# A change to a kernel

A Trainium2 kernel in raw Bass. Each change is traced through the code before it is run; then its result is given, and at the end why.

## The inputs

The reference program's inputs, by name, type and shape:

~~~text
x: float32 [2, 1024, 256]
cond_1024: float32 [2, 256]
L0_cond_Wx: float32 [256, 256]
L0_cond_Wh: float32 [256, 256]
L0_cond_b: float32 [256]
L1_cond_Wx: float32 [256, 1024]
L1_cond_Wh: float32 [256, 1024]
L1_cond_b: float32 [1024]
L2_cond_Wx: float32 [256, 256]
L2_cond_Wh: float32 [256, 256]
L2_cond_b: float32 [256]
L3_cond_Wx: float32 [256, 1024]
L3_cond_Wh: float32 [256, 1024]
L3_cond_b: float32 [1024]
~~~

## The kernel

This version passes the check below.

~~~python
from contextlib import ExitStack
import numpy as np
import concourse.bass as bass
from concourse import mybir
F32 = mybir.dt.float32
F16 = mybir.dt.float16
BF16 = mybir.dt.bfloat16
I32 = mybir.dt.int32
ALU = mybir.AluOpType
TANH = mybir.ActivationFunctionType.Tanh
COPY = mybir.ActivationFunctionType.Copy
AX = mybir.AxisListType
P = 128
B, T, D = 2, 1024, 256
KT = D // P
CH = 16
NCH = T // CH
BODY = 2 * CH
NL = 4
IS_LSTM = [False, True, False, True]
LAG = [0, 28, 48, 76]
RNN_PHASE = LAG[0] % CH
LSTM_PHASE = LAG[1] % CH
STREAMS = [(0, 1), (2, 3)]
STEPS = LAG[3] + T
LOOP_FROM = 3 * BODY
LOOP_TO = T - BODY
HSCALE = 2.0 ** 14
TOP = 2.0 ** 14
LEAST_MAX = 2.0 ** -20
EXPONENT_BITS = 0x7F800000
GATES = [4 * KT if lstm else KT for lstm in IS_LSTM]
TILE0 = [0, GATES[0], GATES[0] + GATES[1], GATES[0] + GATES[1] + GATES[2]]
NT = sum(GATES)
CRIT = [0, 1, 2, 3, 6, 7]
OGATE = [4, 5]
RNN_TILES = [0, 1]
SIGMOID_COLS = 3 * D
BANK = 512
COLS = 2 * B
CRIT_STEP = len(CRIT) * COLS
REST_STEP = KT * COLS
CRIT_BANK = [[0, 1], [2, 3]]
O_BANK = [4, 6]
R_BANK = [7, 5]
REST_REGION = CH * REST_STEP
def bias_patterns():
    out = np.zeros((3, 32, NT, CH * B), np.float32)
    for tile in range(NT):
        out[:, tile, tile] = 1.0
    return out.reshape(96, -1)
def build(nc, x, cond, wx, wh, bias, pattern, half, out):
    ctx = ExitStack()
    with ctx:
        def sb(name, shape, dt=F32):
            return ctx.enter_context(nc.sbuf_tensor(name, shape, dt))
        def sem(name):
            return ctx.enter_context(nc.semaphore(name))
        wh_f = sb("wh_f", [P, KT, NT * P])
        wx_f = sb("wx_f", [P, KT, NT * P])
        wh_p = sb("wh_p", [P, 2, KT, NT * P], F16)
        cond_f = sb("cond_f", [P, KT, B])
        bias_f = sb("bias_f", [96, P])
        bias_r = sb("bias_r", [96, 2, P])
        bias_s = sb("bias_s", [96, 3, P], BF16)
        bias_p = sb("bias_p", [96, P], BF16)
        patt = sb("patt", [96, NT, CH * B], BF16)
        half_c = sb("half_c", [96, 1])
        largest = sb("largest", [P, 3])
        largest_all = sb("largest_all", [P, 3])
        power = sb("power", [P, 3])
        x_w = sb("x_w", [P, 1])
        total = sb("total", [P, 1])
        inv = sb("inv", [P, 2])
        wh_scale = sb("wh_scale", [P, 1])
        wx_scale = sb("wx_scale", [P, 1])
        b_scale = sb("b_scale", [P, 1])
        z_scale = sb("z_scale", [P, 1])
        up = sb("up", [P, KT * CH * B])
        down = sb("down", [P, KT * CH * B])
        xsplit = sb("xsplit", [P, KT, CH * B])
        x_all = sb("x_all", [P, T * KT * B])
        wx_p = sb("wx_p", [P, 2, KT, NT * P], F16)
        xtmp = [sb(f"xtmp{l}", [P, KT, CH * B]) for l in range(NL)]
        x_p = [sb(f"x_p{l}", [P, 2, KT, 2, CH * B], F16) for l in range(NL)]
        xs = [sb(f"x{l}", [P, 2, KT, CH * B]) for l in range(NL + 1)]
        x_out = sb("x_out", [P, 2, KT * CH * B])
        zr = [sb(f"zr{g}", [P, 2 * KT * B]) for g in range(2)]
        gates = [sb(f"gates{g}", [P, 16]) for g in range(2)]
        rest = [sb(f"rest{g}", [P, 12]) for g in range(2)]
        mult = [sb(f"mult{g}", [P, 8]) for g in range(2)]
        prod = [sb(f"prod{g}", [P, 8]) for g in range(2)]
        hist = [sb(f"hist{g}", [P, 2, BODY, KT, B]) for g in range(2)]
        h_p = [sb(f"h_p{g}", [P, 2, KT, 2, B], F16) for g in range(2)]
        ps = ctx.enter_context(nc.psum_tensor("ps", [P, 8 * BANK], F32))
        wh_loaded = sem("wh_loaded")
        wx_loaded = sem("wx_loaded")
        x_loaded = sem("x_loaded")
        small_loaded = sem("small_loaded")
        consts_set = sem("consts_set")
        largest_found = sem("largest_found")
        largest_shared = sem("largest_shared")
        prep_chain = sem("prep_chain")
        pool_chain = sem("pool_chain")
        scales_set = sem("scales_set")
        weights_split = sem("weights_split")
        weights0_scaled = sem("weights0_scaled")
        weights0_high = sem("weights0_high")
        weights0_split = sem("weights0_split")
        bias_cleared = sem("bias_cleared")
        bias_split = sem("bias_split")
        out_stored = sem("out_stored")
        x_ready = [sem(f"x_ready{l}") for l in range(NL + 1)]
        out_ready = sem("out_ready")
        x_tmp_ready = [sem(f"x_tmp_ready{l}") for l in range(NL)]
        x_split = [sem(f"x_split{l}") for l in range(NL)]
        projected = [sem(f"projected{l}") for l in range(NL)]
        crit_done = [sem(f"crit_done{g}") for g in range(2)]
        rest_done = [sem(f"rest_done{g}") for g in range(2)]
        zc_ready = [sem(f"zc_ready{g}") for g in range(2)]
        zr_ready = [sem(f"zr_ready{g}") for g in range(2)]
        gates_ready = [sem(f"gates_ready{g}") for g in range(2)]
        rest_ready = [sem(f"rest_ready{g}") for g in range(2)]
        prod_ready = [sem(f"prod_ready{g}") for g in range(2)]
        cell_ready = [sem(f"cell_ready{g}") for g in range(2)]
        o_ready = [sem(f"o_ready{g}") for g in range(2)]
        tanh_c_ready = [sem(f"tanh_c_ready{g}") for g in range(2)]
        hist_ready = [sem(f"hist_ready{g}") for g in range(2)]
        h_ready = [sem(f"h_ready{g}") for g in range(2)]
        block = ctx.enter_context(nc.Block())
        def works(layer, s):
            return LAG[layer] <= s < LAG[layer] + T
        def stream_works(g, s):
            return any(works(l, s) for l in STREAMS[g])
        def rest_start(g):
            return LAG[STREAMS[g][0]]
        def crit_start(g):
            return LAG[STREAMS[g][1]]
        def all_steps(eng, body, first=0, last=STEPS):
            for s in range(first, LOOP_FROM):
                body(0, s, False)
            with eng.Fori(LOOP_FROM, LOOP_TO - BODY + 1, BODY) as base:
                for j in range(BODY):
                    body(base, j, True)
            for s in range(LOOP_TO, last):
                body(0, s, False)
        def time_of(base, j, steady):
            return LOOP_FROM + j if steady else j
        def lstm_window(s):
            return (s - LSTM_PHASE) // CH
        def crit_columns(g, s):
            w = lstm_window(s)
            return CRIT_BANK[g][w % 2] * BANK + (s - LSTM_PHASE) % CH * CRIT_STEP
        def o_columns(g, s):
            w = lstm_window(s)
            return O_BANK[w % 2] * BANK + g * REST_REGION + (s - LSTM_PHASE) % CH * REST_STEP
        def r_columns(g, s):
            return R_BANK[s // CH % 2] * BANK + g * REST_REGION + s % CH * REST_STEP
        def zc_view(g, s):
            c = CRIT_BANK[g][lstm_window(s) % 2] * BANK + CH * CRIT_STEP
            return ps[:, c:c + len(CRIT) * B]
        @block.sync
        def _(sp):
            for l in (0, 1):
                sp.dma_start(wh_f[:, :, TILE0[l] * P:(TILE0[l] + GATES[l]) * P],
                             wh[l].rearrange("(k p) n -> p k n", p=P)).then_inc(wh_loaded, 16)
                sp.dma_start(wx_f[:, :, TILE0[l] * P:(TILE0[l] + GATES[l]) * P],
                             wx[l].rearrange("(k p) n -> p k n", p=P)).then_inc(wx_loaded, 16)
            sp.dma_start(cond_f[:, :, :], cond).then_inc(small_loaded, 16)
            sp.dma_start(patt[:, :, :], pattern.rearrange("p (m c) -> p m c", m=NT)).then_inc(small_loaded, 16)
            sp.dma_start(half_c[:, :], half).then_inc(small_loaded, 16)
            sp.dma_start(x_all[:, :], x).then_inc(x_loaded, 16)
            def body(base, j, steady):
                s = time_of(base, j, steady)
                if s % CH == LSTM_PHASE + 1 and s >= LAG[3] + CH:
                    t = j - 1 - LAG[3]
                    p = (s - 1 - LAG[3]) // CH % 2
                    sp.wait_ge(out_ready, base + t)
                    sp.dma_start(out[:, bass.ds((base + (t - CH)) * (KT * B), CH * KT * B)],
                                 x_out[:, 1 - p, :]).then_inc(out_stored, 16)
            all_steps(sp, body, last=STEPS + 2)
            sp.wait_ge(out_stored, 16 * NCH)
        @block.gpsimd
        def _(pool):
            nc.gpsimd.memset(up[:, :], HSCALE).then_inc(consts_set, 1)
            nc.gpsimd.memset(down[:, :], 1.0 / HSCALE).then_inc(consts_set, 1)
            pool.wait_ge(largest_found, 3)
            nc.gpsimd.partition_all_reduce(largest_all[:, :], largest[:, :], P, bass.bass_isa.ReduceOp.max)\
                .then_inc(largest_shared, 1)
            pool.wait_ge(consts_set, 2)
            def flat(a, l, p):
                return a[l][:, p, :, :].rearrange("p k c -> p (k c)")
            def split_x(l, base, done, s_done):
                p = (s_done // CH - 1) % 2
                if s_done > CH:
                    pool.wait_ge(x_split[l], base + (done - CH))
                if s_done > BODY:
                    pool.wait_ge(projected[l], base + (done - BODY))
                pool.wait_ge(x_ready[l], base + done)
                nc.gpsimd.tensor_tensor(x_p[l][:, p, :, 0, :], xs[l][:, p, :, :], xsplit[:, :, :], ALU.mult)
                nc.gpsimd.tensor_tensor(xtmp[l][:, :, :], xs[l][:, p, :, :], xsplit[:, :, :], ALU.mult)\
                    .then_inc(x_tmp_ready[l], CH)
                pool.wait_ge(x_tmp_ready[l], base + done)
                nc.gpsimd.tensor_tensor(x_p[l][:, p, :, 1, :], xtmp[l][:, :, :], x_p[l][:, p, :, 0, :],
                                        ALU.subtract).then_inc(x_split[l], CH)
            def take_x(base, j, s):
                p = s // CH % 2
                if s >= BODY:
                    pool.wait_ge(x_ready[1], base + (j - CH))
                    pool.wait_ge(x_split[0], base + (j - CH))
                nc.gpsimd.tensor_tensor(flat(xs, 0, p), x_all[:, bass.ds((base + j) * (KT * B), CH * KT * B)],
                                        up[:, :], ALU.mult).then_inc(x_ready[0], CH)
                split_x(0, base, j + CH, s + CH)
            def residual(l, base, j, s):
                g = l // 2
                p = (s - LAG[l] - CH) // CH % 2
                done = j - LAG[l]
                pool.wait_ge(hist_ready[g], base + (j - rest_start(g)))
                if l < NL - 1:
                    if s - LAG[l] > BODY:
                        pool.wait_ge(x_ready[l + 2], base + (done - BODY))
                        pool.wait_ge(x_split[l + 1], base + (done - BODY))
                elif s - LAG[l] > CH:
                    pool.wait_ge(out_ready, base + (done - CH))
                slot = (s - CH) % BODY
                first = min(CH, BODY - slot)
                dst = xs[l + 1][:, p, :, :].rearrange("p k (t b) -> p t k b", b=B)
                src = xs[l][:, p, :, :].rearrange("p k (t b) -> p t k b", b=B)
                for a, z in ((0, first), (first, CH)):
                    if a < z:
                        at = (slot + a) % BODY
                        nc.gpsimd.tensor_tensor(dst[:, a:z], src[:, a:z],
                                                hist[g][:, l % 2, at:at + z - a, :, :], ALU.add)\
                            .then_inc(x_ready[l + 1], z - a)
                if l < NL - 1:
                    split_x(l + 1, base, done, s - LAG[l])
                if l == NL - 1:
                    pool.wait_ge(x_ready[NL], base + done)
                    if s - LAG[l] > CH:
                        pool.wait_ge(out_stored, base + (done - CH))
                    nc.gpsimd.tensor_tensor(x_out[:, p, :], flat(xs, NL, p), down[:, :], ALU.mult)\
                        .then_inc(out_ready, CH)
            pool.wait_ge(scales_set, 1)
            nc.gpsimd.tensor_scalar(xsplit[:, :, :].rearrange("p k c -> p (k c)"), up[:, :],
                                    inv[:, 1:2], TOP / HSCALE ** 2, ALU.mult, ALU.mult).then_inc(pool_chain, 1)
            pool.wait_ge(pool_chain, 1)
            pool.wait_ge(x_loaded, 16)
            take_x(0, 0, 0)
            chain = [1]
            for l in (1, 2, 3):
                for w, parts, w_scale in ((wx_f, wx_p, wx_scale), (wh_f, wh_p, wh_scale)):
                    c, z = TILE0[l] * P, (TILE0[l] + GATES[l]) * P
                    mid = c + SIGMOID_COLS if IS_LSTM[l] else c
                    for a, b, f in ((c, mid, 0.5), (mid, z, 1.0)):
                        if a < b:
                            for to in (parts[:, 0, :, a:b], w[:, :, a:b]):
                                last = nc.gpsimd.tensor_scalar(to, w[:, :, a:b], w_scale[:, :], f,
                                                               ALU.mult, ALU.mult)
                    last.then_inc(pool_chain, 1)
                    chain[0] += 1
                    pool.wait_ge(pool_chain, chain[0])
                    nc.gpsimd.tensor_tensor(parts[:, 1, :, c:z], w[:, :, c:z], parts[:, 0, :, c:z],
                                            ALU.subtract).then_inc(weights_split, 1)
                if l == 1:
                    take_x(0, CH, CH)
            def body(base, j, steady):
                s = time_of(base, j, steady)
                if s % CH == RNN_PHASE:
                    for l in (0, 2):
                        if steady or LAG[l] + CH <= s <= LAG[l] + T:
                            residual(l, base, j, s)
                if s % CH == 4 and s >= CH and (steady or s - 4 + CH < T):
                    take_x(base, j - 4 + CH, s - 4 + CH)
                if s % CH == LSTM_PHASE:
                    for l in (1, 3):
                        if steady or LAG[l] + CH <= s <= LAG[l] + T:
                            residual(l, base, j, s)
            all_steps(pool, body, last=STEPS + 1)
        @block.scalar
        def _(act):
            for l in (2, 3):
                act.dma_start(wh_f[:, :, TILE0[l] * P:(TILE0[l] + GATES[l]) * P],
                              wh[l].rearrange("(k p) n -> p k n", p=P)).then_inc(wh_loaded, 16)
            act.wait_ge(bias_cleared, 1)
            for q in range(3):
                for l in range(NL):
                    act.dma_start(bias_f[32 * q + TILE0[l]:32 * q + TILE0[l] + GATES[l], :],
                                  bias[l].rearrange("(m n) -> m n", n=P)).then_inc(small_loaded, 16)
            for l in (2, 3):
                act.dma_start(wx_f[:, :, TILE0[l] * P:(TILE0[l] + GATES[l]) * P],
                              wx[l].rearrange("(k p) n -> p k n", p=P)).then_inc(wx_loaded, 16)
            act.preload_act_table(TANH)
            act.wait_ge(weights0_scaled, 2)
            cols = slice(TILE0[0] * P, (TILE0[0] + GATES[0]) * P)
            for w, parts in ((wx_f, wx_p), (wh_f, wh_p)):
                nc.scalar.activation(parts[:, 0, :, cols], w[:, :, cols], COPY).then_inc(weights0_high, 1)
            act.wait_ge(scales_set, 1)
            z_factor = act.alloc_register("z_factor")
            act.reg_load(z_factor, z_scale[0:1, 0:1].bitcast(I32))
            def body(base, j, steady):
                s = time_of(base, j, steady)
                for g in range(2):
                    rnn, lstm = (works(l, s) for l in STREAMS[g])
                    if lstm:
                        act.wait_ge(zc_ready[g], base + (j - crit_start(g) + 1))
                        nc.scalar.activation(gates[g][:, 0:12], zc_view(g, s), TANH, scale=z_factor)\
                            .then_inc(gates_ready[g], 1)
                    if rnn or lstm:
                        act.wait_ge(zr_ready[g], base + (j - rest_start(g) + 1))
                        a, z = (0 if lstm else 4), (8 if rnn else 4)
                        nc.scalar.activation(rest[g][:, a:z], zr[g][:, a:z], TANH, scale=z_factor)\
                            .then_inc(rest_ready[g], 1)
                    if lstm:
                        act.wait_ge(cell_ready[g], base + (j - crit_start(g) + 1))
                        nc.scalar.activation(rest[g][:, 8:12], gates[g][:, 12:16], TANH, scale=0.5)\
                            .then_inc(tanh_c_ready[g], 1)
            all_steps(act, body)
        @block.vector
        def _(dve):
            for g in range(2):
                nc.vector.memset(gates[g][:, 12:16], 0.0)
                nc.vector.memset(mult[g][:, 0:4], HSCALE)
            nc.vector.memset(bias_f[:, :], 0.0).then_inc(bias_cleared, 1)
            chain = [0]
            def link(ins):
                chain[0] += 1
                ins.then_inc(prep_chain, 1)
                dve.wait_ge(prep_chain, chain[0])
            for n, (a, loaded, axes, count) in enumerate(((wh_f[:, :, :], wh_loaded, AX.XY, NL),
                                                          (wx_f[:, :, :], wx_loaded, AX.XY, NL),
                                                          (x_all[:, :], x_loaded, AX.X, 1))):
                dve.wait_ge(loaded, 16 * count)
                nc.vector.tensor_reduce(largest[:, n:n + 1], a, axes, ALU.max, apply_absolute_value=True)\
                    .then_inc(largest_found, 1)
            dve.wait_ge(largest_shared, 1)
            link(nc.vector.tensor_scalar(largest_all[:, 2:3], largest_all[:, 2:3], float(NL - 1), None, ALU.add))
            link(nc.vector.tensor_scalar(power[:, :].bitcast(I32), largest_all[:, :].bitcast(I32),
                                         EXPONENT_BITS, None, ALU.bitwise_and))
            link(nc.vector.tensor_tensor(x_w[:, :], power[:, 1:2], power[:, 2:3], ALU.mult))
            link(nc.vector.scalar_tensor_tensor(total[:, :], power[:, 0:1], LEAST_MAX, x_w[:, :], ALU.max, ALU.max))
            nc.vector.reciprocal(inv[:, 0:1], total[:, :])
            link(nc.vector.reciprocal(inv[:, 1:2], power[:, 2:3]))
            nc.vector.tensor_scalar(wh_scale[:, :], inv[:, 0:1], TOP, None, ALU.mult)
            nc.vector.tensor_scalar(wx_scale[:, :], inv[:, 0:1], power[:, 2:3], HSCALE, ALU.mult, ALU.mult)
            nc.vector.tensor_scalar(b_scale[:, :], inv[:, 0:1], TOP * HSCALE, None, ALU.mult)
            last = nc.vector.tensor_scalar(z_scale[:, :], total[:, :], 1.0 / (TOP * HSCALE), None, ALU.mult)
            last.then_inc(scales_set, 1)
            dve.wait_ge(scales_set, 1)
            cols = slice(TILE0[0] * P, (TILE0[0] + GATES[0]) * P)
            for w, w_scale in ((wx_f, wx_scale), (wh_f, wh_scale)):
                nc.vector.tensor_scalar(w[:, :, cols], w[:, :, cols], w_scale[:, :], None, ALU.mult)\
                    .then_inc(weights0_scaled, 1)
            dve.wait_ge(small_loaded, 16 * (3 + 3 * NL))
            link(nc.vector.tensor_scalar(cond_f[:, :, :], cond_f[:, :, :], HSCALE, None, ALU.mult))
            r = [bias_r[:, 0, :], bias_r[:, 1, :]]
            link(nc.vector.tensor_scalar(r[0], bias_f[:, :], b_scale[0:96, :], half_c[:, :],
                                         ALU.mult, ALU.mult))
            for q in range(3):
                link(nc.vector.tensor_copy(bias_s[:, q, :], r[q % 2]))
                if q < 2:
                    link(nc.vector.tensor_tensor(r[1 - q % 2], r[q % 2], bias_s[:, q, :], ALU.subtract))
            for q in range(3):
                rows = slice(32 * q, 32 * q + 32)
                last = nc.vector.tensor_copy(bias_p[rows, :], bias_s[rows, q, :])
            last.then_inc(bias_split, 1)
            for n, (w, parts) in enumerate(((wx_f, wx_p), (wh_f, wh_p))):
                dve.wait_ge(weights0_high, n + 1)
                nc.vector.tensor_tensor(parts[:, 1, :, cols], w[:, :, cols], parts[:, 0, :, cols],
                                        ALU.subtract).then_inc(weights0_split, 1)
            def reduce_crit(g, base, j, s):
                dve.wait_ge(crit_done[g], base + (j - crit_start(g) + 1))
                c = crit_columns(g, s)
                z = ps[:, c:c + CRIT_STEP].rearrange("p (m q b) -> p m b q", q=2, b=B)
                nc.vector.tensor_reduce(zc_view(g, s).rearrange("p (m b) -> p m b", b=B), z, AX.X, ALU.add)\
                    .then_inc(zc_ready[g], 1)
            def reduce_rest(g, base, j, s, rnn, lstm):
                dve.wait_ge(rest_done[g], base + (j - rest_start(g) + 1))
                o, r = o_columns(g, s), r_columns(g, s)
                dst = zr[g][:, :].rearrange("p (l m b) -> p l m b", l=2, b=B)
                z = ps[:, o:o + REST_STEP]
                spans = [(o, 0, 2, r - o)] if rnn and lstm and abs(o - r) < 2 * BANK else \
                    [(o, 0, 1, 1)] * lstm + [(r, 1, 1, 1)] * rnn
                for c, l, n, stride in spans:
                    z = ps[:, c:c + REST_STEP]
                    z = bass.AP(z.tensor, z.offset, [list(z.ap[0]), [stride, n], [COLS, KT], [1, B], [B, 2]])
                    last = nc.vector.tensor_reduce(dst[:, l:l + n], z, AX.X, ALU.add)
                last.then_inc(zr_ready[g], 1)
            def products(g, base, j):
                dve.wait_ge(gates_ready[g], base + (j - crit_start(g) + 1))
                nc.vector.scalar_tensor_tensor(prod[g][:, :], gates[g][:, 0:8], 1.0, gates[g][:, 8:16],
                                               ALU.add, ALU.mult).then_inc(prod_ready[g], 1)
            def cell(g, base, j):
                dve.wait_ge(prod_ready[g], base + (j - crit_start(g) + 1))
                nc.vector.scalar_tensor_tensor(gates[g][:, 12:16], prod[g][:, 4:8], 0.5, prod[g][:, 0:4],
                                               ALU.mult, ALU.add).then_inc(cell_ready[g], 1)
            def o_gate(g, base, j):
                dve.wait_ge(rest_ready[g], base + (j - rest_start(g) + 1))
                nc.vector.tensor_scalar(mult[g][:, 4:8], rest[g][:, 0:4], 1.0, 0.5 * HSCALE,
                                        ALU.add, ALU.mult).then_inc(o_ready[g], 1)
            def h_views(g, s, rnn, lstm):
                lay = slice(0 if rnn else 1, 2 if lstm else 1)
                n = KT * B
                a, z = lay.start * n, lay.stop * n
                ins = (mult[g][:, a:z].rearrange("p (l k b) -> p l k b", k=KT, b=B),
                       rest[g][:, 4 + a:4 + z].rearrange("p (l k b) -> p l k b", k=KT, b=B))
                return ins, hist[g][:, lay, s % BODY, :, :], h_p[g][:, lay, :, 0, :], h_p[g][:, lay, :, 1, :]
            def hidden(g, base, j, s, rnn, lstm):
                if lstm:
                    dve.wait_ge(o_ready[g], base + (j - crit_start(g) + 1))
                    dve.wait_ge(tanh_c_ready[g], base + (j - crit_start(g) + 1))
                else:
                    dve.wait_ge(rest_ready[g], base + (j - rest_start(g) + 1))
                for l in STREAMS[g]:
                    if works(l, s) and (s - LAG[l]) % CH == 0 and s - LAG[l] >= BODY:
                        dve.wait_ge(x_ready[l + 1], base + (j - LAG[l] - CH))
                (m, t), hf, high, _ = h_views(g, s, rnn, lstm)
                nc.vector.tensor_tensor(high, m, t, ALU.mult)
                nc.vector.tensor_tensor(hf, m, t, ALU.mult).then_inc(hist_ready[g], 1)
            def hidden_low(g, base, j, s, rnn, lstm):
                dve.wait_ge(hist_ready[g], base + (j - rest_start(g) + 1))
                _, hf, high, low = h_views(g, s, rnn, lstm)
                nc.vector.tensor_tensor(low, hf, high, ALU.subtract).then_inc(h_ready[g], 1)
            def body(base, j, steady):
                s = time_of(base, j, steady)
                now = [[works(l, s) for l in STREAMS[g]] for g in range(2)]
                before = [works(l, s - 1) for l in STREAMS[1]]
                (rnn_a, lstm_a), (rnn_b, lstm_b) = now
                if any(before):
                    hidden(1, base, j - 1, s - 1, *before)
                if lstm_a:
                    reduce_crit(0, base, j, s)
                if any(before):
                    hidden_low(1, base, j - 1, s - 1, *before)
                if lstm_a:
                    products(0, base, j)
                if rnn_a or lstm_a:
                    reduce_rest(0, base, j, s, rnn_a, lstm_a)
                if lstm_a:
                    cell(0, base, j)
                    o_gate(0, base, j)
                if rnn_a or lstm_a:
                    hidden(0, base, j, s, rnn_a, lstm_a)
                if lstm_b:
                    reduce_crit(1, base, j, s)
                if rnn_a or lstm_a:
                    hidden_low(0, base, j, s, rnn_a, lstm_a)
                if lstm_b:
                    products(1, base, j)
                if rnn_b or lstm_b:
                    reduce_rest(1, base, j, s, rnn_b, lstm_b)
                if lstm_b:
                    cell(1, base, j)
                    o_gate(1, base, j)
            all_steps(dve, body, last=STEPS + 1)
        @block.tensor
        def _(pe):
            def weights(w, l, tile, kt):
                c = (TILE0[l] + tile) * P
                return w[:, kt, c:c + P]
            def recurrent(l, tiles, c, first, base, j, done):
                g, lay = l // 2, l % 2
                for m, tile in enumerate(tiles):
                    for kt in range(KT):
                        if first:
                            last = nc.tensor.matmul(ps[:, c + m * COLS:c + m * COLS + B],
                                                    weights(wh_f, l, tile, kt), cond_f[:, kt, :],
                                                    start=False, stop=True, skip_group_check=True)
                            continue
                        for part in range(2):
                            last = nc.tensor.matmul(ps[:, c + m * COLS:c + (m + 1) * COLS],
                                                    weights(wh_p[:, part], l, tile, kt),
                                                    h_p[g][:, lay, kt, :, :],
                                                    start=False, stop=True, skip_group_check=True)
                if done is not None:
                    last.then_inc(done, 1)
            def chunk_columns(l, tile, s):
                if not IS_LSTM[l]:
                    c, m, step = r_columns(l // 2, s), tile, REST_STEP
                elif tile in CRIT:
                    c, m, step = crit_columns(l // 2, s), CRIT.index(tile), CRIT_STEP
                else:
                    c, m, step = o_columns(l // 2, s), OGATE.index(tile), REST_STEP
                z = ps[:, c:c + CH * step].rearrange("p (t m q b) -> p m q t b", t=CH, q=2, b=B)
                return z[:, m]
            def bias_fill(layers, tiles, s):
                start = True
                for l in layers:
                    if works(l, s):
                        for tile in tiles:
                            nc.tensor.matmul(chunk_columns(l, tile, s)[:, 0], bias_p[:, :],
                                             patt[:, TILE0[l] + tile, :],
                                             start=start, stop=True, skip_group_check=True)
                            start = False
            def project(l, tile, kt, base, j, s, begins, ends):
                if begins:
                    pe.wait_ge(x_split[l], base + (j - LAG[l] + CH))
                p = (s - LAG[l]) // CH % 2
                for part in range(2):
                    mm = nc.tensor.matmul(chunk_columns(l, tile, s), weights(wx_p[:, part], l, tile, kt),
                                          x_p[l][:, p, kt, :, :].rearrange("p q c -> p (q c)"),
                                          start=False, stop=True, skip_group_check=True)
                if ends:
                    mm.then_inc(projected[l], CH)
            order = {True: CRIT + OGATE, False: RNN_TILES}
            def fill_jobs(phase):
                lstm = [(l, t, k) for l in (1, 3) for t in order[True] for k in range(KT)]
                rnn = [(l, t, k) for l in (0, 2) for t in order[False] for k in range(KT)]
                if 1 <= phase <= 11:
                    return lstm[3 * (phase - 1):3 * phase]
                if phase == 12:
                    return rnn[0:3]
                if phase == 13:
                    return rnn[3:5]
                if phase == 14:
                    return rnn[5:8]
                return []
            bias_jobs = {0: ((0, 2), RNN_TILES, CH),
                         13: ((1,), CRIT, LSTM_PHASE + CH - 13), 14: ((3,), CRIT, LSTM_PHASE + CH - 14),
                         15: ((1, 3), OGATE, LSTM_PHASE + CH - 15)}
            def fill(base, j, s, steady, half):
                phase = s % CH
                if half == 0 and phase in bias_jobs:
                    layers, tiles, at = bias_jobs[phase]
                    bias_fill(layers, tiles, s + at)
                jobs = fill_jobs(phase)
                for l, tile, kt in (jobs[1:] if half else jobs[:1]):
                    at = (LSTM_PHASE if IS_LSTM[l] else CH) - phase
                    start = s + at
                    if not works(l, start):
                        continue
                    tiles = order[IS_LSTM[l]]
                    if start == LAG[l] and l and (tile, kt) == (tiles[0], 0):
                        pe.wait_ge(weights_split, 2 * l)
                    project(l, tile, kt, base, j + at, start, (tile, kt) == (tiles[0], 0),
                            (tile, kt) == (tiles[-1], KT - 1))
            pe.wait_ge(bias_split, 1)
            bias_fill((0,), RNN_TILES, 0)
            pe.wait_ge(weights0_split, 2)
            for tile in RNN_TILES:
                for kt in range(KT):
                    project(0, tile, kt, 0, 0, 0, (tile, kt) == (0, 0), (tile, kt) == (RNN_TILES[-1], KT - 1))
            def body(base, j, steady):
                s = time_of(base, j, steady)
                for g in range(2):
                    rnn_l, lstm_l = STREAMS[g]
                    rnn, lstm = works(rnn_l, s), works(lstm_l, s)
                    if (rnn or lstm) and (steady or s > rest_start(g)):
                        pe.wait_ge(h_ready[g], base + (j - rest_start(g)))
                    if lstm:
                        recurrent(lstm_l, CRIT, crit_columns(g, s), s == LAG[lstm_l], base, j, crit_done[g])
                    if rnn or lstm:
                        if g == 1:
                            if stream_works(0, s):
                                pe.wait_ge(zr_ready[0], base + (j + 1))
                        elif stream_works(1, s - 1):
                            pe.wait_ge(zr_ready[1], base + (j - rest_start(1)))
                    if lstm:
                        recurrent(lstm_l, OGATE, o_columns(g, s), s == LAG[lstm_l], base, j,
                                  None if rnn else rest_done[g])
                    if rnn:
                        recurrent(rnn_l, RNN_TILES, r_columns(g, s), s == LAG[rnn_l], base, j, rest_done[g])
                    fill(base, j, s, steady, g)
            all_steps(pe, body)
def kernel(x, cond_1024, L0_cond_Wx, L0_cond_Wh, L0_cond_b, L1_cond_Wx, L1_cond_Wh, L1_cond_b,
           L2_cond_Wx, L2_cond_Wh, L2_cond_b, L3_cond_Wx, L3_cond_Wh, L3_cond_b):
    import ml_dtypes
    import concourse.bacc as bacc
    from concourse.bass_utils import run_bass_kernel_spmd
    nc = bacc.Bacc("TRN2", target_bir_lowering=False, num_devices=1)
    xt = np.asarray(x).reshape(B, NCH, CH, KT, P).transpose(4, 1, 3, 2, 0).reshape(P, -1)
    arrays = {
        "x": xt,
        "cond": np.asarray(cond_1024).reshape(B, KT, P).transpose(2, 1, 0),
        "Wx0": L0_cond_Wx, "Wx1": L1_cond_Wx, "Wx2": L2_cond_Wx, "Wx3": L3_cond_Wx,
        "Wh0": L0_cond_Wh, "Wh1": L1_cond_Wh, "Wh2": L2_cond_Wh, "Wh3": L3_cond_Wh,
        "b0": L0_cond_b, "b1": L1_cond_b, "b2": L2_cond_b, "b3": L3_cond_b,
        "pattern": bias_patterns().astype(ml_dtypes.bfloat16),
    }
    half = np.ones((3, 32, 1), np.float32)
    for l in range(NL):
        if IS_LSTM[l]:
            half[:, TILE0[l]:TILE0[l] + SIGMOID_COLS // P] = 0.5
    arrays["half"] = half.reshape(96, 1)
    arrays = {k: np.ascontiguousarray(v) for k, v in arrays.items()}
    ap = {k: nc.dram_tensor(k, v.shape, mybir.dt.from_np(v.dtype), kind="ExternalInput").ap()
          for k, v in arrays.items()}
    out = nc.dram_tensor("out", (P, T * KT * B), F32, kind="ExternalOutput").ap()
    build(nc, ap["x"], ap["cond"], [ap[f"Wx{l}"] for l in range(NL)], [ap[f"Wh{l}"] for l in range(NL)],
          [ap[f"b{l}"] for l in range(NL)], ap["pattern"], ap["half"], out)
    r = run_bass_kernel_spmd(nc, [arrays], core_ids=[0])
    y = np.asarray(r.results[0]["out"]).reshape(P, NCH, KT, CH, B)
    return np.ascontiguousarray(y.transpose(4, 1, 3, 2, 0).reshape(B, T, D))
~~~

## The check

Each version is built for the chip and then run in the instruction-level simulator with its race detector on. The run must end, and the outputs must be finite and agree with the reference within bounds. A version can fail by a data race, a semaphore race, a deadlock, NaN or inf, wrong values, a read of memory that it has not written, or a refusal by the build. The simulator fills memory that was never written with NaN and refuses most reads of bytes that still belong to an earlier tile.

## Change 1, to the kernel above

~~~diff
--- before.py
+++ after.py
@@ -41,8 +41,8 @@
 CRIT_STEP = len(CRIT) * COLS
 REST_STEP = KT * COLS
 CRIT_BANK = [[0, 1], [2, 3]]
-O_BANK = [4, 6]
-R_BANK = [7, 5]
+O_BANK = [4, 5]
+R_BANK = [6, 7]
 REST_REGION = CH * REST_STEP
 def bias_patterns():
     out = np.zeros((3, 32, NT, CH * B), np.float32)
@@ -85,7 +85,8 @@
         x_p = [sb(f"x_p{l}", [P, 2, KT, 2, CH * B], F16) for l in range(NL)]
         xs = [sb(f"x{l}", [P, 2, KT, CH * B]) for l in range(NL + 1)]
         x_out = sb("x_out", [P, 2, KT * CH * B])
-        zr = [sb(f"zr{g}", [P, 2 * KT * B]) for g in range(2)]
+        zo = [sb(f"zo{g}", [P, KT * B]) for g in range(2)]
+        zr = [sb(f"zr{g}", [P, KT * B]) for g in range(2)]
         gates = [sb(f"gates{g}", [P, 16]) for g in range(2)]
         rest = [sb(f"rest{g}", [P, 12]) for g in range(2)]
         mult = [sb(f"mult{g}", [P, 8]) for g in range(2)]
@@ -116,11 +117,14 @@
         x_split = [sem(f"x_split{l}") for l in range(NL)]
         projected = [sem(f"projected{l}") for l in range(NL)]
         crit_done = [sem(f"crit_done{g}") for g in range(2)]
-        rest_done = [sem(f"rest_done{g}") for g in range(2)]
+        o_done = [sem(f"o_done{g}") for g in range(2)]
+        rnn_done = [sem(f"rnn_done{g}") for g in range(2)]
         zc_ready = [sem(f"zc_ready{g}") for g in range(2)]
+        zo_ready = [sem(f"zo_ready{g}") for g in range(2)]
         zr_ready = [sem(f"zr_ready{g}") for g in range(2)]
         gates_ready = [sem(f"gates_ready{g}") for g in range(2)]
-        rest_ready = [sem(f"rest_ready{g}") for g in range(2)]
+        tanh_o_ready = [sem(f"tanh_o_ready{g}") for g in range(2)]
+        tanh_r_ready = [sem(f"tanh_r_ready{g}") for g in range(2)]
         prod_ready = [sem(f"prod_ready{g}") for g in range(2)]
         cell_ready = [sem(f"cell_ready{g}") for g in range(2)]
         o_ready = [sem(f"o_ready{g}") for g in range(2)]
@@ -305,11 +309,13 @@
                         act.wait_ge(zc_ready[g], base + (j - crit_start(g) + 1))
                         nc.scalar.activation(gates[g][:, 0:12], zc_view(g, s), TANH, scale=z_factor)\
                             .then_inc(gates_ready[g], 1)
-                    if rnn or lstm:
+                        act.wait_ge(zo_ready[g], base + (j - crit_start(g) + 1))
+                        nc.scalar.activation(rest[g][:, 0:4], zo[g][:, :], TANH, scale=z_factor)\
+                            .then_inc(tanh_o_ready[g], 1)
+                    if rnn:
                         act.wait_ge(zr_ready[g], base + (j - rest_start(g) + 1))
-                        a, z = (0 if lstm else 4), (8 if rnn else 4)
-                        nc.scalar.activation(rest[g][:, a:z], zr[g][:, a:z], TANH, scale=z_factor)\
-                            .then_inc(rest_ready[g], 1)
+                        nc.scalar.activation(rest[g][:, 4:8], zr[g][:, :], TANH, scale=z_factor)\
+                            .then_inc(tanh_r_ready[g], 1)
                     if lstm:
                         act.wait_ge(cell_ready[g], base + (j - crit_start(g) + 1))
                         nc.scalar.activation(rest[g][:, 8:12], gates[g][:, 12:16], TANH, scale=0.5)\
@@ -373,18 +379,16 @@
                 z = ps[:, c:c + CRIT_STEP].rearrange("p (m q b) -> p m b q", q=2, b=B)
                 nc.vector.tensor_reduce(zc_view(g, s).rearrange("p (m b) -> p m b", b=B), z, AX.X, ALU.add)\
                     .then_inc(zc_ready[g], 1)
-            def reduce_rest(g, base, j, s, rnn, lstm):
-                dve.wait_ge(rest_done[g], base + (j - rest_start(g) + 1))
-                o, r = o_columns(g, s), r_columns(g, s)
-                dst = zr[g][:, :].rearrange("p (l m b) -> p l m b", l=2, b=B)
-                z = ps[:, o:o + REST_STEP]
-                spans = [(o, 0, 2, r - o)] if rnn and lstm and abs(o - r) < 2 * BANK else \
-                    [(o, 0, 1, 1)] * lstm + [(r, 1, 1, 1)] * rnn
-                for c, l, n, stride in spans:
-                    z = ps[:, c:c + REST_STEP]
-                    z = bass.AP(z.tensor, z.offset, [list(z.ap[0]), [stride, n], [COLS, KT], [1, B], [B, 2]])
-                    last = nc.vector.tensor_reduce(dst[:, l:l + n], z, AX.X, ALU.add)
-                last.then_inc(zr_ready[g], 1)
+            def parts_sum(dst, c, ready):
+                z = ps[:, c:c + REST_STEP].rearrange("p (m q b) -> p m b q", q=2, b=B)
+                nc.vector.tensor_reduce(dst.rearrange("p (m b) -> p m b", b=B), z, AX.X, ALU.add)\
+                    .then_inc(ready, 1)
+            def reduce_o(g, base, j, s):
+                dve.wait_ge(o_done[g], base + (j - crit_start(g) + 1))
+                parts_sum(zo[g][:, :], o_columns(g, s), zo_ready[g])
+            def reduce_rnn(g, base, j, s):
+                dve.wait_ge(rnn_done[g], base + (j - rest_start(g) + 1))
+                parts_sum(zr[g][:, :], r_columns(g, s), zr_ready[g])
             def products(g, base, j):
                 dve.wait_ge(gates_ready[g], base + (j - crit_start(g) + 1))
                 nc.vector.scalar_tensor_tensor(prod[g][:, :], gates[g][:, 0:8], 1.0, gates[g][:, 8:16],
@@ -394,7 +398,7 @@
                 nc.vector.scalar_tensor_tensor(gates[g][:, 12:16], prod[g][:, 4:8], 0.5, prod[g][:, 0:4],
                                                ALU.mult, ALU.add).then_inc(cell_ready[g], 1)
             def o_gate(g, base, j):
-                dve.wait_ge(rest_ready[g], base + (j - rest_start(g) + 1))
+                dve.wait_ge(tanh_o_ready[g], base + (j - crit_start(g) + 1))
                 nc.vector.tensor_scalar(mult[g][:, 4:8], rest[g][:, 0:4], 1.0, 0.5 * HSCALE,
                                         ALU.add, ALU.mult).then_inc(o_ready[g], 1)
             def h_views(g, s, rnn, lstm):
@@ -405,14 +409,14 @@
                        rest[g][:, 4 + a:4 + z].rearrange("p (l k b) -> p l k b", k=KT, b=B))
                 return ins, hist[g][:, lay, s % BODY, :, :], h_p[g][:, lay, :, 0, :], h_p[g][:, lay, :, 1, :]
             def hidden(g, base, j, s, rnn, lstm):
+                for l in STREAMS[g]:
+                    if works(l, s) and (s - LAG[l]) % CH == 0 and s - LAG[l] >= BODY:
+                        dve.wait_ge(x_ready[l + 1], base + (j - LAG[l] - CH))
+                if rnn:
+                    dve.wait_ge(tanh_r_ready[g], base + (j - rest_start(g) + 1))
                 if lstm:
                     dve.wait_ge(o_ready[g], base + (j - crit_start(g) + 1))
                     dve.wait_ge(tanh_c_ready[g], base + (j - crit_start(g) + 1))
-                else:
-                    dve.wait_ge(rest_ready[g], base + (j - rest_start(g) + 1))
-                for l in STREAMS[g]:
-                    if works(l, s) and (s - LAG[l]) % CH == 0 and s - LAG[l] >= BODY:
-                        dve.wait_ge(x_ready[l + 1], base + (j - LAG[l] - CH))
                 (m, t), hf, high, _ = h_views(g, s, rnn, lstm)
                 nc.vector.tensor_tensor(high, m, t, ALU.mult)
                 nc.vector.tensor_tensor(hf, m, t, ALU.mult).then_inc(hist_ready[g], 1)
@@ -422,35 +426,24 @@
                 nc.vector.tensor_tensor(low, hf, high, ALU.subtract).then_inc(h_ready[g], 1)
             def body(base, j, steady):
                 s = time_of(base, j, steady)
-                now = [[works(l, s) for l in STREAMS[g]] for g in range(2)]
-                before = [works(l, s - 1) for l in STREAMS[1]]
-                (rnn_a, lstm_a), (rnn_b, lstm_b) = now
-                if any(before):
-                    hidden(1, base, j - 1, s - 1, *before)
-                if lstm_a:
-                    reduce_crit(0, base, j, s)
-                if any(before):
-                    hidden_low(1, base, j - 1, s - 1, *before)
-                if lstm_a:
-                    products(0, base, j)
-                if rnn_a or lstm_a:
-                    reduce_rest(0, base, j, s, rnn_a, lstm_a)
-                if lstm_a:
-                    cell(0, base, j)
-                    o_gate(0, base, j)
-                if rnn_a or lstm_a:
-                    hidden(0, base, j, s, rnn_a, lstm_a)
-                if lstm_b:
-                    reduce_crit(1, base, j, s)
-                if rnn_a or lstm_a:
-                    hidden_low(0, base, j, s, rnn_a, lstm_a)
-                if lstm_b:
-                    products(1, base, j)
-                if rnn_b or lstm_b:
-                    reduce_rest(1, base, j, s, rnn_b, lstm_b)
-                if lstm_b:
-                    cell(1, base, j)
-                    o_gate(1, base, j)
+                for g in range(2):
+                    rnn, lstm = (works(l, s) for l in STREAMS[g])
+                    back = 1 - g
+                    other = [works(l, s - back) for l in STREAMS[1 - g]]
+                    if lstm:
+                        reduce_crit(g, base, j, s)
+                    if any(other):
+                        hidden_low(1 - g, base, j - back, s - back, *other)
+                    if lstm:
+                        reduce_o(g, base, j, s)
+                        products(g, base, j)
+                    if rnn:
+                        reduce_rnn(g, base, j, s)
+                    if lstm:
+                        cell(g, base, j)
+                        o_gate(g, base, j)
+                    if rnn or lstm:
+                        hidden(g, base, j, s, rnn, lstm)
             all_steps(dve, body, last=STEPS + 1)
         @block.tensor
         def _(pe):
@@ -507,12 +500,8 @@
                 rnn = [(l, t, k) for l in (0, 2) for t in order[False] for k in range(KT)]
                 if 1 <= phase <= 11:
                     return lstm[3 * (phase - 1):3 * phase]
-                if phase == 12:
-                    return rnn[0:3]
-                if phase == 13:
-                    return rnn[3:5]
-                if phase == 14:
-                    return rnn[5:8]
+                if phase >= 12:
+                    return {12: rnn[0:3], 13: rnn[3:5], 14: rnn[5:6], 15: rnn[6:8]}[phase]
                 return []
             bias_jobs = {0: ((0, 2), RNN_TILES, CH),
                          13: ((1,), CRIT, LSTM_PHASE + CH - 13), 14: ((3,), CRIT, LSTM_PHASE + CH - 14),
@@ -548,17 +537,15 @@
                         pe.wait_ge(h_ready[g], base + (j - rest_start(g)))
                     if lstm:
                         recurrent(lstm_l, CRIT, crit_columns(g, s), s == LAG[lstm_l], base, j, crit_done[g])
-                    if rnn or lstm:
-                        if g == 1:
-                            if stream_works(0, s):
-                                pe.wait_ge(zr_ready[0], base + (j + 1))
-                        elif stream_works(1, s - 1):
-                            pe.wait_ge(zr_ready[1], base + (j - rest_start(1)))
-                    if lstm:
-                        recurrent(lstm_l, OGATE, o_columns(g, s), s == LAG[lstm_l], base, j,
-                                  None if rnn else rest_done[g])
+                    other, back = 1 - g, 1 - g
+                    if lstm and works(STREAMS[other][1], s - back):
+                        pe.wait_ge(zo_ready[other], base + (j - back - crit_start(other) + 1))
+                    if lstm:
+                        recurrent(lstm_l, OGATE, o_columns(g, s), s == LAG[lstm_l], base, j, o_done[g])
+                    if rnn and works(STREAMS[other][0], s - back):
+                        pe.wait_ge(zr_ready[other], base + (j - back - rest_start(other) + 1))
                     if rnn:
-                        recurrent(rnn_l, RNN_TILES, r_columns(g, s), s == LAG[rnn_l], base, j, rest_done[g])
+                        recurrent(rnn_l, RNN_TILES, r_columns(g, s), s == LAG[rnn_l], base, j, rnn_done[g])
                     fill(base, j, s, steady, g)
             all_steps(pe, body)
 def kernel(x, cond_1024, L0_cond_Wx, L0_cond_Wh, L0_cond_b, L1_cond_Wx, L1_cond_Wh, L1_cond_b,
~~~

### Trace

1. The diff, hunk by hunk.
- `O_BANK`/`R_BANK` become [4,5] and [6,7].
- `zr` is split into `zo` and `zr`, each [128,4] F32.
- `rest_done` becomes `o_done`/`rnn_done`, `zr_ready` gains `zo_ready`, and `rest_ready` becomes `tanh_o_ready`/`tanh_r_ready`.
- ACT: one tanh over `rest` 0:8 becomes two, 0:4 and 4:8.
- DVE: `reduce_rest` becomes `reduce_o`/`reduce_rnn`. `o_gate` and `hidden` take the new semaphores. The body is reordered.
- PE: the phase 14 jobs are spread over 14 and 15. The cross-stream wait is split, `zo_ready` before OGATE and `zr_ready` before the RNN tiles, and the latter is guarded by `rnn and works(...)`.

2. Constants: LAG 0, 28, 48, 76; LSTM_PHASE 12; layer 0 works on s 0..1023, layer 1 on 28..1051, layer 2 on 48..1071, layer 3 on 76..1099. REST_STEP is 8 and REST_REGION is 128, so two streams take 256 columns of a 512-column bank. The four O/R banks are distinct from the crit banks 0..3.

3. New names: are all bytes written before read? `zo[g]` is written by `parts_sum(zo[g][:, :], ...)` before `zo_ready`, which ACT awaits. `zr[g]` is the same through `zr_ready`. `rest` 0:4 is read by `o_gate` after `tanh_o_ready`, and 4:8 by `hidden` after `tanh_r_ready`. With lstm alone, `h_views` reads `rest` 8:12 and `mult` 4:8, covered by `tanh_c_ready` and `o_ready`. The reduce operands are PSUM in, SBUF out, F32, on VectorE, which is legal.

4. Counts: at s=28 the first OGATE gives `o_done[0]`=1, and DVE waits 28-28+1=1. `zo_ready[0]` and `tanh_o_ready[0]` also wait for 1. For rnn, s=0 waits 1. At s=1023 `rnn_done[0]` is 1024, and afterwards nothing waits on it. `hist_ready[0]` and `h_ready[0]` continue through 1051 with rest_start 0. These agree.

5. Is there a cycle? DVE at s, g=0: crit(0), low(1,s-1), o(0), products, rnn(0), cell, o_gate, hidden(0). Then g=1: crit(1), low(0,s), o(1), products, rnn(1), cell, o_gate, hidden(1). PE g=1 crit needs `h_ready[1]` of s-1, given by low(1,s-1) in the g=0 half. PE g=0 OGATE waits for `zo_ready[1]` of s-1, issued in the earlier DVE body. PE g=1 RNN waits for `zr_ready[0]` of s, from the g=0 half. ACT's order is gates, o, r, c; DVE supplies zc, zo, zr, cell in that order. DVE runs to STEPS+1, so low(1,1099) is issued. No cycle appears.

6. Reuse of small buffers: can `hidden(g,s)` overwrite `h_p` while PE reads it? `tanh_r_ready` follows `rnn_done`, attached to the last matmul of the step for that stream. With lstm only, `o_ready` follows `o_done`. TensorE matmuls complete in program order, so that closes. ACT's write of `rest` at s follows `h_ready` of s-1 through PE, and that follows `hist_ready` of s-1, so the earlier `hidden` has read it.

7. Bank sharing in the middle, s=500: PE g=0 OGATE shares an O bank with stream 1's read at s-1; the `zo_ready[1]` wait orders it. PE g=0 RNN shares an R bank; `zr_ready[1]` orders it. In g=1 the waits name stream 0 at s. If the other layer is idle at that step, it has no read.

8. Fills. Phases 1..11 project into the next LSTM window's banks, idle since phase 11 of the previous window. Phases 12..15 project into the next R bank, opened by the phase 0 bias job; moving `rnn[6:8]` to phase 15 still precedes the next window's first use, and `projected` lands with its last matmul. The O bias at phase 15 goes to a bank last read at phase 11, step s-4, and `h_ready` covers that.

9. The phase 0 bias job is tighter: `0: ((0, 2), RNN_TILES, CH)` is issued at half 0 of step s and writes the R bank of s+16, which is the same bank as step s-1. Which wait orders it after stream 1's reduction of s-1? At s=512, layers 0 and 2 both work, so `pe.wait_ge(zr_ready[other], ...)` stands before the g=0 RNN matmuls, hence before `fill`. Stream 0's own s-1 read is covered by `h_ready[0]`. Safe there.

10. What about s values where layer 0 has ended and layer 2 has not? Take s=1024 (phase 0, in the unrolled tail from 992). `rnn` for g=0 is `works(0,1024)` = False, and `lstm` = True. PE g=0 executes: wait `h_ready[0]` ≥ 1024; CRIT matmuls; `works(3,1023)` true, so wait `zo_ready[1]` ≥ 1023-76+1=948; OGATE matmuls. The line `if rnn and works(...)` is skipped. Then `fill(..., 0)` calls `bias_fill((0,2), RNN_TILES, 1040)`. Layer 0 is skipped, and layer 2 works at 1040. The bank is R_BANK[65%2]=7.

11. The reader: `reduce_rnn(1, ..., 1023)` reads `r_columns(1,1023)`, R_BANK[63%2]=7, columns 3584+128+15*8 = 3832..3839. The bias matmul's t=15 slots for tiles 0 and 1 are columns 3832, 3833, 3836 and 3837: the same words, on all 128 partitions.

12. Does either wait imply that read? In the DVE body at s=1023, g=1, `hidden_low(0,1023)` (giving `h_ready[0]`=1024) and `reduce_o(1,1023)` (giving `zo_ready[1]`=948) both come before `products(1)`, which waits for ACT's `gates_ready[1]`, and only then `reduce_rnn(1,1023)`. Neither increment implies the read. No other wait stands between OGATE and the bias matmul. The access is unordered.

13. Did the old code have this hole? Its wait was under `if rnn or lstm` with `stream_works(1, s - 1)`, and `zr_ready[1]` covered both halves, so s=1024 did wait. The hole is new. It recurs at s=1040: bias for 1056 goes to bank 6, last read at 1039. By the page "PSUM — Partial Sum Buffer" of the Trainium skill, TensorE writing and VectorE reading one bank and quadrant together is a collision, with no arbitration. Here the bytes overlap too.

14. Weighing: start-up, steady loop, counts and progress hold. The removed joint wait leaves the tail's phase 0 bias fill at s=1024 unordered against stream 1's RNN reduction of step 1023. The missing order exists on every schedule, and wrong values would only follow from it. The forecast is a data race in PSUM bank 7.

Verdict before the run: it fails with a data race (chance of passing: 4 in 100).

### Result

The version failed with a data race.

~~~text
PsumBankConflict: PSUM bank conflict (core 0): PE WRITE(ps) and the earlier DVE READ(ps) both use PSUM bank 7, partitions 0-31, and nothing orders them: the earlier instruction is DVE instruction #17747 and engine PE is only synchronized with DVE instructions through #17745.
Prior Instruction I-8249 : DVE TensorReduce wait:S[rnn_done1]>=976 out=[dt.float32@zr1_set:[[4, 128], [1, 4]]] in=[dt.float32@ps_set+3832:[[4096, 128], [4, 2], [1, 2], [2, 2]]] op=AluOpType.add axis=AxisListType.X  update:S[zr_ready1]++1
Current Instruction I-20880 :  PE Matmult out=[dt.float32@ps_set+3712:[[4096, 128], [8, 16], [1, 2]]] in=[dt.bfloat16@patt_set+320:[[640, 96], [1, 32]], dt.bfloat16@bias_p_set:[[128, 96], [1, 128]]] start_tensor_calc=True stop_tensor_calc=True tile_size=(128, 128) tile_position=(0, 0) 
~~~

## Trying a fix

Step 12 found this, with steps 10 and 11: the message's PE write at ps+3712 is the phase 0 bias fill for layer 2, and DVE #17747, reading ps+3832, is the reduction awaiting `rnn_done1` 976. PE is synchronized only through #17745. The `rnn` guard drops the `zr_ready[1]` wait.

~~~diff
--- before.py
+++ after.py
@@ -543,5 +543,5 @@
                     if lstm:
                         recurrent(lstm_l, OGATE, o_columns(g, s), s == LAG[lstm_l], base, j, o_done[g])
-                    if rnn and works(STREAMS[other][0], s - back):
+                    if (rnn or lstm) and works(STREAMS[other][0], s - back):
                         pe.wait_ge(zr_ready[other], base + (j - back - rest_start(other) + 1))
                     if rnn:
~~~

At s=1024 PE now waits for `zr_ready[1]` 976 before the fill, and at s=1040 for 992. Those reductions need only PE work issued one step earlier, so no cycle appears. From s=1052 both guards are off, but the phase 0 job at 1056 targets 1072, where neither RNN layer works. Counts stay put, and the split waits remain. What remains is a second fault elsewhere in the reordered body that the first one hid. Chance of passing: 90 in 100.

The patched version passed the check.

The pass confirms the patched version as a whole, which was not run on a chip. The patch cures the fault: PE waits for the RNN reduction of the step before in steps 1024 to 1051. Only 1024 and 1040 issue a phase 0 bias fill that needs it, so the other 26 waits order more than this fault needs. The split of waits and semaphores stays.

## Why change 1 failed

The rule comes from the message and from "PSUM — Partial Sum Buffer" of the Trainium skill: two engines in one bank and quadrant collide without arbitration, so a semaphore must order them. Before the change, the joint wait under `if rnn or lstm:` with `stream_works(1, s - 1)` gave that order, even with layer 0 idle. The kernel could go wrong on a chip: nothing orders the pair, and the matmul can also overwrite words still to be reduced.

The trace in hindsight. The forecast was right. Steps 10 to 12 decided it: the skipped `if rnn and works(...)`, columns 3832 to 3839, and a `zo_ready[1]` wait for 948 whose increment comes before the read. Recounted, they agree with the message. The result bears out step 12 that no other wait implies the read. Step 13's recurrence at 1040, bias for 1056 in bank 6 last read at 1039, follows from the code, but no run shows it in the failing version. The patched version's wait covers it as well, since `lstm` and `works(2, 1039)` both hold at that step.

To carry over. When one shared wait is split into per-layer waits, list every later instruction on that queue that relied on it, here the phase 0 bias fill, and test the steps where one layer of the stream has not begun or has already ended.
